# A change to a kernel

A Trainium2 kernel in raw Bass. Each change is traced through the code before it is run; then its result is given, and at the end why.

## The inputs

From the reference program:

~~~python
kernel_name = 'mk_gnn_preln_d2_gnn_r8_b230d1'
~~~

The reference program's inputs, by name, type and shape:

~~~text
x: float32 [6250, 256]
src: int32 [100000]
dst: int32 [100000]
edge_type_64: int32 [100000]
L0_gnn_w_in: float32 [256, 256]
L0_gnn_b_in: float32 [256]
L0_gnn_ln1_g: float32 [2, 256]
L0_gnn_ln1_b: float32 [2, 256]
L0_gnn_ln2_g: float32 [2, 256]
L0_gnn_ln2_b: float32 [2, 256]
L0_gnn_wq: float32 [2, 256, 256]
L0_gnn_bq: float32 [2, 256]
L0_gnn_wk: float32 [2, 256, 256]
L0_gnn_bk: float32 [2, 256]
L0_gnn_wv: float32 [2, 256, 256]
L0_gnn_bv: float32 [2, 256]
L0_gnn_wo: float32 [2, 256, 256]
L0_gnn_bo: float32 [2, 256]
L0_gnn_w1: float32 [2, 256, 1024]
L0_gnn_b1: float32 [2, 1024]
L0_gnn_w2: float32 [2, 1024, 256]
L0_gnn_b2: float32 [2, 256]
L1_gnn_query_emb: float32 [256]
L1_gnn_Wq: float32 [256, 256]
L1_gnn_bq: float32 [256]
L1_gnn_Wk: float32 [256, 256]
L1_gnn_bk: float32 [256]
L1_gnn_Wv: float32 [256, 256]
L1_gnn_bv: float32 [256]
L1_gnn_rel_w: float32 [64, 64]
L1_gnn_Wo: float32 [256, 256]
L1_gnn_bo: float32 [256]
L1_gnn_gamma: float32 [256]
L1_gnn_beta: float32 [256]
~~~

## The kernel

This version passes the check below. Parts that the changes do not touch are left out, as marked.

~~~python
from contextlib import ExitStack, nullcontext
import numpy as np
import concourse.bass as bass
from concourse import mybir
F32 = mybir.dt.float32
I32 = mybir.dt.int32
BF16 = mybir.dt.bfloat16
ALU = mybir.AluOpType
ACT = mybir.ActivationFunctionType
AX_X = mybir.AxisListType.X
P = 128
N = 6250
E = 100000
D = 256
F = 1024
NB = -(-N // P)
NPAD = NB * P
KD = D // P
KF = F // P
EP = -(-E // P)
EPAD = EP * P
CH = 4
CPS = 6
W = CH * CPS
KMAX = NB + E // W
HB = 17
NHB = EP // HB // 2
TYPES = 64
GROUPS = W * TYPES // 512
CLASSES = 64
SKIP = 8191
BIG = 3e38
EPS = 1e-5
# ... lines 34 to 39 stand in the diff
RING = 4
SETTLED = []
DEPTH = 3
SCATTER_LAG = 5
STORE_LAG = 5
def settle(eng):
    eng.sem_inc(SETTLED[0], 1)
class Steps:
    def __init__(self, eng, sem, base=0):
        self.eng, self.sem, self.base, self.n = eng, sem, base, 0
    def __call__(self, ins):
        self.n += 1
        ins.then_inc(self.sem, 1)
        self.eng.wait_ge(self.sem, self.base + self.n)
class Passed:
    def __init__(self, eng, semaphore, by=1):
        self.eng, self.semaphore, self.by = eng, semaphore, by
        self.count = eng.alloc_register()
        eng.reg_mov(self.count, 0)
    def wait(self):
        self.eng.reg_add(self.count, self.count, self.by)
        self.eng.wait_ge(self.semaphore, self.eng.snap(self.count, min_val=1))
def pick(eng, which, do, choices=(0, 1)):
    if isinstance(which, int):
# ... lines 64 to 69 left out
    with eng.If(which < choices[half]):
        pick(eng, which, do, choices[:half])
        eng.nop()
    with eng.Else():
        pick(eng, which, do, choices[half:])
        eng.nop()
def build(nc, x, src, dst, edge_type_64, w, out):
    with ExitStack() as ctx:
# ... lines 78 to 91 left out
        kv_dram = [dram(f"kv_dram{l}", [N, 2 * D]) for l in range(3)]
        rec_dram = [dram("rec_dram0", [NB, P, REC])] + [dram(f"rec_dram{l}", [NB, P, 4 * D]) for l in (1, 2)]
        kv = sb("kv", [P, 2 * W, 2 * D])
        arena = kv[:].rearrange("p a b -> p (a b)")
        used = [0]
        def carve(n, dt=F32, shape=None):
            words = n if dt != BF16 else -(-n // 2)
            view = arena[:, used[0]:used[0] + words].bitcast(dt)[:, 0:n]
            used[0] += words
            assert used[0] <= 2 * W * 2 * D
            return view
        ident = sb("ident", [P, P])
# ... lines 104 to 138 left out
        rec_out = sb("rec_out", [P, OUT_RING, REC])
        scatter_to = sb("scatter_to", [P, RING], I32)
        idx = sb("idx", [P, 2, W], I32)
        meta = sb("meta", [P, META_RING, 2 * W])
# ... lines 143 to 148 left out
        prod = sb("prod", [P, D])
# ... lines 150 to 172 left out
        ps_acc = pb("ps_acc", [P, 512])
# ... lines 174 to 187 left out
        EW = EP + W
# ... lines 189 to 202 left out
        before = carve(CLASSES * NB)
# ... lines 204 to 241 left out
        def bias_load(at, row):
            return bias_rest[:, at:at + D], row.rearrange("(a n) -> a n", a=1).broadcast_to([3, D])
# ... lines 244 to 272 left out
        with nc.Block() as block:
            @block.sync
            def _(sp):
# ... lines 276 to 282 left out
                with sp.Fori(0, NHB) as i:
# ... lines 284 to 309 left out
            def _(act):
                act.wait_ge(t_ld_edges, 32)
                settle(act)
                with act.Fori(0, NHB) as i:
                    for u in range(2):
                        with act.If(i >= 1):
                            act.wait_ge(t_winst[u], 16 * i)
                            settle(act)
                        for n in range(2):
                            at = edge_i[:, bass.ds(n * EW + (i * 2 + u) * HB, 1)]
                            at = bass.AP(tensor=at.tensor, offset=at.offset, ap=[at.ap[0], [1, HB], [1, W]])
                            ins = nc.scalar.copy(window_sb[u][:, :, n * W:(n + 1) * W], at)
                        ins.then_inc(t_win, 1)
            @block.tensor
            def _(pe):
# ... lines 325 to 327 left out
                with pe.Fori(0, NHB) as i:
                    for u in range(2):
                        pe.wait_ge(t_oh, i * 2 + u + 2)
                        for t in range(HB):
                            mm = nc.tensor.matmul(ps_w[:, 0:NB], oh_lo[u][:, t, :], oh_hi[u][:, t, :], start=False,
                                                  stop=False, skip_group_check=True)
                        mm.then_inc(t_hist, 1)
# ... lines 335 to 346 left out
                nc.tensor.transpose(ps_t[0:NB, 0, :], deg_rank, ident[:]).then_inc(t_degT, 1)
            @block.vector
            def _(dve):
# ... lines 350 to 363 left out
                nc.vector.tensor_scalar(ident[:], iota_f[:], part_f[:], None, ALU.is_equal)
# ... lines 365 to 374 left out
                counted = Passed(dve, t_hist)
                with dve.Fori(0, NHB) as i:
                    for u in range(2):
                        with dve.If(i >= 1):
                            counted.wait()
                            settle(dve)
                        at = bass.ds((i * 2 + u) * HB, HB)
                        nc.vector.tensor_tensor(
                            oh_lo[u], iota_b.unsqueeze(1).broadcast_to([P, HB, P]),
                            lo_b[:, at].unsqueeze(2).broadcast_to([P, HB, P]), ALU.is_equal)
                        nc.vector.tensor_tensor(
                            oh_hi[u], iota_b[:, 0:NB].unsqueeze(1).broadcast_to([P, HB, NB]),
                            hi_b[:, at].unsqueeze(2).broadcast_to([P, HB, NB]), ALU.is_equal).then_inc(t_oh, 1)
# ... lines 388 to 440 left out
                ceil_div(b0[:, 2:3], b0[:, 0:1], CH)
                ceil_div(b0[:, 3:4], b0[:, 2:3], CPS)
                step(nc.vector.tensor_scalar(b0[:, 4:5], b0[:, 3:4], -1.0, -float(CPS), ALU.add, ALU.mult))
# ... lines 444 to 457 left out
        class Blocks:
            def __init__(self, eng):
                self.eng = eng
                self.chunks = eng.alloc_register()
                self.rounds = eng.alloc_register()
                eng.reg_mov(self.chunks, 0)
                eng.reg_mov(self.rounds, 0)
            def next(self, b):
                def word(c, lo, hi):
                    sl = slice(2 * b + c, 2 * b + c + 1) if isinstance(b, int) else bass.ds(2 * b + c, 1)
                    return self.eng.value_load(block_row[0:1, sl], min_val=lo, max_val=hi)
                last, earlier = word(0, 1, CPS), word(1, 0, KMAX)
                before = [self.eng.snap(reg, min_val=0, max_val=most)
                          for reg, most in ((self.chunks, KMAX * CPS), (self.rounds, KMAX))]
                self.eng.reg_add(self.chunks, self.chunks, earlier * CPS + last)
                self.eng.reg_add(self.rounds, self.rounds, earlier + 1)
                return last, before[0], earlier, before[1]
        def round_number(k):
            return nc.s_assert_within(k, 0, KMAX - 1, skip_runtime_bounds_check_because="a block has a round per W edges of its fullest node at most")
        def behind(b, lag):
            return nc.s_assert_within(b - lag, 0, NB - 1 - lag, skip_runtime_bounds_check_because="runs only where b is at least the lag")
        def one(parity):
            return slice(parity, parity + 1) if isinstance(parity, int) else bass.ds(parity, 1)
# ... lines 481 to 493 left out
        def transposes(to, of, done):
            for c in range(KD):
                mm = nc.tensor.transpose(to[:, c, :], of[:, c * P:(c + 1) * P], ident[:])
            mm.then_inc(done, 1)
        def bias(to, at):
            nc.tensor.matmul(to, ones_rows[:], bias_parts[:, at:at + to.shape[-1]], start=True, stop=False)
        def project(to, ofT, wt, at, cols=(0, D)):
            a, z = cols
            bias(to, at + a)
            for c in range(KD):
                mm = nc.tensor.matmul(to, ofT[:, c, :], wt[:, c, a:z], start=False, stop=(c == KD - 1))
            return mm
# ... lines 506 to 527 left out
        def exists(b):
            return not isinstance(b, int) or 0 <= b < NB
        with nc.Block() as block:
            @block.sync
            def _(sp):
                blocks = Blocks(sp)
                with sp.Fori(0, NB) as b:
                    _, _, earlier, before_b = blocks.next(b)
                    with sp.Fori(0, earlier + 1) as j:
                        k = round_number(before_b + j)
                        sp.wait_ge(p_slot, k + 1)
                        sp.dma_start(slot_index[bass.ds(k, 1)].rearrange("a p w -> p (a w)"),
                                     flat(idx[:, one(k % 2), :])).then_inc(p_slotst, 16)
                        sp.dma_start(slot_meta[bass.ds(k, 1)].rearrange("a p w -> p (a w)"),
                                     flat(meta[:, one(k % 2), :])).then_inc(p_slotst, 16)
# ... lines 543 to 545 left out
            def _(pool):
                def gather_x(b):
                    def do(u):
                        pool.indirect_dma_start(
                            rec_in[:, u, AT_X:AT_X + D], None, x,
                            bass.IndirectOffsetOnAxis(ap=scatter_to[:, u:u + 1], axis=0),
                            bounds_check=N - 1, oob_is_err=False).then_inc(p_x[u % 2], 16)
# ... lines 553 to 555 left out
                def scatter_kv(b):
                    def do(u):
                        pool.indirect_dma_start(
                            kv_dram[0], bass.IndirectOffsetOnAxis(ap=scatter_to[:, u:u + 1], axis=0),
                            rec_in[:, u, AT_K:AT_K + 2 * D], None, bounds_check=N - 1,
                            oob_is_err=False).then_inc(p_kvst[u % 2], 16)
# ... lines 562 to 564 left out
                def gather_windows(k):
                    def do(u):
                        pool.indirect_dma_start(
                            window[:, u, :], None, windows, bass.IndirectOffsetOnAxis(ap=window_at[:, u:u + 1], axis=0),
                            bounds_check=EPAD - 1, oob_is_err=False).then_inc(p_win, 16)
# ... lines 570 to 572 left out
                def iteration(b):
# ... lines 574 to 578 left out
                    with pool.Fori(0, earlier + 1) as j:
                        gather_windows(before_b + j + 1)
                    pool.nop()
# ... lines 582 to 584 left out
                iteration(0)
                iteration(1)
                with pool.Fori(2, NB - 1) as b:
                    iteration(b)
                iteration(NB - 1)
# ... lines 590 to 594 left out
                pool.wait_ge(p_win, pool.snap(blocks.rounds, min_val=1) * 16 + 16)
                settle(pool)
            @block.vector
            def _(dve):
                def number_nodes(b):
                    if not isinstance(b, int) or b >= RING:
# ... lines 601 to 626 left out
                def slots(b, earlier, before_b):
                    with dve.Fori(0, earlier + 1) as j:
# ... lines 629 to 632 left out
                        with dve.If(j < earlier):
# ... lines 634 to 636 left out
                        with dve.Else():
# ... lines 638 to 640 left out
                        with dve.If(k >= 2):
                            stored.wait()
                            settle(dve)
                        m = flat(meta[:, one(k % 2), :])
# ... lines 645 to 651 left out
                        nc.vector.tensor_scalar(flat(idx[:, one(k % 2), :]), index_f[:], float(SKIP), None,
# ... lines 653 to 655 left out
                    dve.nop()
                def iteration(b):
# ... lines 658 to 670 left out
                    if exists(b):
                        slots(b, earlier, before_b)
                        if not isinstance(b, int) or b < 2 * W:
                            nc.vector.tensor_copy(kv[:, one(b), :].rearrange("p a (z d) -> p (a z) d", d=D),
                                                  zeros_b[:].unsqueeze(1).broadcast_to([P, 2, D]))
                stored = Passed(dve, p_slotst, 32)
# ... lines 677 to 680 left out
                for b in range(RING - 1):
                    iteration(b)
                with dve.Fori(RING - 1, NB - 1) as b:
                    iteration(b)
                iteration(NB - 1)
                iteration(NB)
            @block.scalar
            def _(act):
                def record(b):
# ... lines 690 to 693 left out
                    if not isinstance(b, int) or b:
# ... lines 695 to 697 left out
                def iteration(b):
# ... lines 699 to 722 left out
                iteration(0)
                iteration(1)
                with act.Fori(2, NB) as b:
                    iteration(b)
                iteration(NB)
# ... lines 728 to 730 left out
            def _(pe):
                def iteration(b):
# ... lines 733 to 736 left out
                        pe.wait_ge(p_xnb, b)
                        transposes(ps_t2, xnb, p_tb)
                    if exists(b):
                        pe.wait_ge(p_taT, b + 1)
                        project(ps_w[:, 0:D], xnaT, w_in, B_IN).then_inc(p_h, 1)
                    if exists(b - 1):
                        pe.wait_ge(p_tbT, b)
                        if not isinstance(b, int) or b >= 2:
                            pe.wait_ge(p_rec, b - 1)
                            settle(pe)
                        project_qkv(0, xnbT, p_qkv)
                iteration(0)
                iteration(1)
# ... lines 750 to 760 stand in the diff
            H = HEADS[l]
            DH = D // H
            scale = 1.0 / float(np.sqrt(DH))
            typed = l == 2
            by_rec = 32 if l == 1 else 16
            kept = AT_K if l == 0 else AT_V
            s = dict(between, **{name: sem(f"l{l}_{name}") for name in moved_by_dma})
            if l:
                with nc.Block() as block:
# ... lines 770 to 776 stand in the diff
            chunks = kv[:].rearrange("p (r s) d -> p r s d", s=CH)
            def last_round(counts):
                last, chunks_before, earlier, rounds_before = counts
                return (round_number(rounds_before + earlier), chunks_before + earlier * CPS, last)
            def iterate(eng, iteration, peeled=DEPTH):
                whole = NB - 1 if typed else NB
                for b in range(peeled):
                    iteration(b)
                with eng.Fori(peeled, whole) as b:
                    iteration(b)
                for b in range(whole, NB + DEPTH):
                    iteration(b)
            def last_block(b):
                return isinstance(b, int) and b == NB - 1
            def next_round(k):
                return round_number(k + 1)
            def earlier_rounds(eng, counts, do):
                _, chunks_before, earlier, rounds_before = counts
                with eng.If(earlier > 0):
                    with eng.Fori(0, earlier) as j:
                        do(round_number(rounds_before + j), chunks_before + j * CPS, CPS)
                    eng.nop()
            with nc.Block() as block:
                @block.sync
                def _(sp):
# ... lines 802 to 812 stand in the diff
                            settle(sp)
                        sp.dma_start(flat(idx[:, one(k % 2), :]),
                                     slot_index[bass.ds(k, 1)].rearrange("a p w -> p (a w)")).then_inc(s["idx"], 16)
                        with sp.If(k >= META_RING):
                            scored.wait()
                            settle(sp)
                        with sp.If(k >= 1):
                            sp.wait_ge(s["meta"], 16 * k)
                            settle(sp)
                        sp.dma_start(flat(meta[:, one(k % META_RING), :]),
                                     slot_meta[bass.ds(k, 1)].rearrange("a p w -> p (a w)")).then_inc(s["meta"], 16)
                    def load_record(b):
                        def load(a, z, of):
                            sp.dma_start(flat(rec_in[:, one(b % RING), a:z]), of).then_inc(s["rec"], 16)
                        with sp.If(b >= RING):
                            released.wait()
                            settle(sp)
                        with sp.If(b >= 1):
                            sp.wait_ge(s["rec"], by_rec * b)
# ... lines 832 to 841 left out
                    with sp.Fori(0, NB) as b:
# ... lines 843 to 845 left out
                        with sp.If(earlier > 0):
                            with sp.Fori(0, earlier) as j:
                                load_slots(round_number(rounds_before + j + 1))
                            sp.nop()
                @block.gpsimd
                def _(pool):
                    summed, recorded = Passed(pool, s["summed"]), Passed(pool, s["recq"])
                    scattered, stored = Passed(pool, s["scat"], 16), Passed(pool, s["recst"], 16)
                    def scatter(b):
                        def do(u):
                            if typed:
# ... lines 857 to 859 left out
                            pool.indirect_dma_start(
                                to, bass.IndirectOffsetOnAxis(ap=scatter_to[:, u:u + 1], axis=0), of, None,
                                bounds_check=N - 1, oob_is_err=False).then_inc(s["scat"], 16)
                        recorded.wait()
                        settle(pool)
                        with pool.If(b >= 1) if not isinstance(b, int) else nullcontext():
                            scattered.wait()
                            settle(pool)
                        pick(pool, b % OUT_RING, do, range(OUT_RING))
                        if typed:
                            return
                        with pool.If(b >= 1) if not isinstance(b, int) else nullcontext():
                            stored.wait()
                            settle(pool)
                        pool.dma_start(rec_dram[l + 1][one(b)].rearrange("a p n -> p (a n)"),
# ... lines 875 to 888 stand in the diff
                                gather(c)
                            pool.nop()
                    blocks = Blocks(pool)
                    with pool.Fori(0, NB) as b:
                        counts = blocks.next(b)
# ... lines 894 to 902 stand in the diff
                        with pool.If(b >= SCATTER_LAG):
                            scatter(behind(b, SCATTER_LAG))
                            pool.nop()
                    for b in range(NB - SCATTER_LAG, NB):
                        scatter(b)
                    scattered.wait()
                    settle(pool)
                    if not typed:
                        stored.wait()
                        settle(pool)
                @block.vector
                def _(dve):
                    def chunk_of(k, c, z):
# ... lines 916 to 932 stand in the diff
                                at, at, rel_of(k, c).unsqueeze(2).broadcast_to([P, CH, H, DH]),
                                ALU.add).then_inc(s["relk"], 1)
                        def products(c):
                            if typed:
                                dve.wait_ge(s["relk"], chunk0 + c + 1)
                            at = chunk_of(k, c, 0)
# ... lines 939 to 966 stand in the diff
                    def rel_of(k, c):
                        at = slice(c * CH * TYPES, (c + 1) * CH * TYPES) if isinstance(c, int) else bass.ds(
# ... lines 969 to 974 stand in the diff
                        step(nc.vector.tensor_tensor(smw[:, 0:W * H].rearrange("p (s h) -> p s h", h=H),
                                                     scw.rearrange("p (s h) -> p s h", h=H), cap, ALU.min))
                        step(nc.vector.tensor_reduce(mrun[:, 0:H], smw.rearrange("p (s h) -> p h s", h=H), AX_X,
                                                     ALU.max))
                        view = smw.rearrange("p (s h) -> p s h", h=H)
                        nc.vector.tensor_tensor(view, view, mrun[:, 0:H].unsqueeze(1).broadcast_to([P, W + 1, H]),
                                                ALU.subtract).then_inc(s["to_exp"], 1)
                    def rescale(step, b, k):
                        dve.wait_ge(s["exped"], k + 1)
                        dve.wait_ge(s["acc"], k + b + 1)
                        alpha = exw[:, W * H:]
                        step(nc.vector.tensor_tensor(
                            acc_scaled[:].rearrange("p (h d) -> p h d", h=H), acc[:].rearrange("p (h d) -> p h d", h=H),
                            alpha.unsqueeze(2).broadcast_to([P, H, DH]), ALU.mult))
                        step(nc.vector.tensor_tensor(alpha, alpha, zrun[:, 0:H], ALU.mult))
                        nc.vector.tensor_reduce(zrun[:, 0:H], exw.rearrange("p (s h) -> p h s", h=H), AX_X,
                                                ALU.add).then_inc(s["scaled"], 1)
                    def weigh(k, chunk0, filled):
                        with dve.Fori(0, filled) as c:
                            at = chunk_of(k, c, 1).rearrange("p s (h d) -> p s h d", h=H)
                            wt = exw[:, bass.ds(c * (CH * H), CH * H)].rearrange("p (s h) -> p s h", h=H)
                            nc.vector.tensor_tensor(at, at, wt.unsqueeze(3).broadcast_to([P, CH, H, DH]),
                                                    ALU.mult).then_inc(s["weighted"], 1)
                        dve.nop()
                    def start(b):
                        dve.wait_ge(s["rec"], by_rec * (b + 1))
                        r = rec_in[:, one(b % RING), :]
                        step = Steps(dve, s["start"], b * (1 if typed else 2))
                        if typed:
                            nc.vector.memset(mrun[:], -1e37)
                            step(nc.vector.memset(zrun[:], 0.0))
                        else:
                            nc.vector.memset(zrun[:], 1.0)
                            step(nc.vector.tensor_tensor(prod[:], flat(r[:, :, AT_Q:AT_Q + D]), flat(r[:, :, AT_K:AT_K + D]), ALU.mult))
                            step(nc.vector.tensor_reduce(mrun[:, 0:H], prod[:].rearrange("p (h d) -> p h d", h=H),
                                                         AX_X, ALU.add))
                    def weight_sums(b, k):
                        step = Steps(dve, s["norm"], b * 2)
                        dve.wait_ge(s["scaled"], k + 1)
                        if typed:
# ... lines 1015 to 1019 left out
                    def finish(b, rounds):
# ... lines 1021 to 1024 left out
                        if typed:
                            ins.then_inc(s["mixed"], 1)
                            dve.wait_ge(s["mixed"], b + 1)
                            ins = nc.vector.scalar_tensor_tensor(
                                out=agg[:], in0=flat(rec_in[:, one(b % RING), AT_V:AT_V + D]), scalar=no_edge[:, one(b)],
                                in1=agg[:], op0=ALU.mult, op1=ALU.add)
                        ins.then_inc(s["agg"], 1)
                    def residual(b):
                        step = Steps(dve, s["residual"], b * 2)
                        dve.wait_ge(s["w"], b + 1)
                        step(nc.vector.tensor_tensor(h1[:], flat(rec_in[:, one(b % RING), AT_H:AT_H + D]),
                                                     ps_t2_w[:, D:2 * D],
                                                     ALU.add))
                        stats(step, 0, h1[:], s["var1"])
                    def second(b):
                        step = Steps(dve, s["second"], b * (1 if typed else 2))
# ... lines 1041 to 1050 stand in the diff
                            step(nc.vector.tensor_tensor(xna[:], xna[:], gamma[:], ALU.mult))
                            nc.vector.tensor_tensor(xnb[:], beta[:], x_in, ALU.add).then_inc(s["outx"], 1)
                            dve.wait_ge(s["outx"], b + 1)
                            nc.vector.tensor_tensor(flat(to[:, :, 0:D]), xna[:], xnb[:], ALU.add).then_inc(s["recq"], 1)
                            return
                        dve.wait_ge(s["f2"], b + 1)
                        if l == 0:
                            h = flat(to[:, :, AT_H:AT_H + D])
                            step(nc.vector.tensor_tensor(h, h1[:], ps_w[:, D:2 * D], ALU.add))
                            stats(step, 1, h, s["var2"])
                        else:
                            step(nc.vector.tensor_tensor(h1[:], h1[:], ps_w[:, D:2 * D], ALU.add))
                            x1 = flat(to[:, :, AT_X:AT_X + D])
# ... lines 1064 to 1072 left out
                    def iteration(b):
# ... lines 1074 to 1076 left out
                        if exists(b):
                            counts = blocks.next(b)
                            k, chunk0, filled = last_round(counts)
# ... lines 1080 to 1083 left out
                            def whole(k, chunk0, filled):
                                extra = Steps(dve, s["round"], dve.snap(extras, min_val=0))
                                scores(b, k, chunk0, filled)
                                maxima(extra, k, chunk0, filled)
                                rescale(extra, b, k)
                                weigh(k, chunk0, filled)
                                dve.reg_add(extras, extras, 4)
                            late = exists(b - 1)
                            earlier = counts[2]
                            if late:
                                settle(dve)
                                with dve.If(earlier > 0):
# ... lines 1096 to 1099 left out
                            def finish_late():
                                settle(dve)
                                with dve.If(earlier == 0):
                                    finish_last()
                            scores(b, k, chunk0, filled, finish_late if late else lambda: None)
                            second_part()
                            maxima(last, k, chunk0, filled)
                        else:
                            if exists(b - 1):
                                finish(b - 1, dve.snap(blocks.rounds, min_val=1))
                            second_part()
                        if exists(b - 1):
                            residual(b - 1)
                        if exists(b):
                            rescale(last, b, k)
                        if exists(b - 2) and not typed:
                            scales2(b - 2)
                        if exists(b - 1):
                            scales1(b - 1)
# ... lines 1119 to 1136 stand in the diff
                    def exp_round(k):
                        act.wait_ge(s["to_exp"], k + 1)
                        nc.scalar.activation(exw, smw, ACT.Exp, scale=scale).then_inc(s["exped"], 1)
                    def relation_rows(k):
                        act.wait_ge(s["meta"], 16 * (k + 1))
                        settle(act)
                        nc.scalar.copy(types[:], flat(meta[:, one(k % META_RING), W:2 * W])).then_inc(s["types"], 1)
                        act.wait_ge(s["typesT"], k + 1)
                        nc.scalar.copy(typesT, ps_types).then_inc(s["typesTs"], 1)
                        def away(g):
                            act.wait_ge(s["pairs"], k * GROUPS + g + 1)
                            nc.scalar.activation(onehotT[:, g, :], ps_pairs[g], ACT.Abs,
                                                 bias=minus_type[:]).then_inc(s["away"], 1)
# ... lines 1150 to 1163 left out
                    def start(b):
                        act.wait_ge(s["rec"], by_rec * (b + 1))
                        if not isinstance(b, int) or b:
                            act.wait_ge(s["agg"], b)
                            settle(act)
                        if typed:
# ... lines 1170 to 1187 left out
                    def normed2(b):
                        to = rec_out[:, one(b % OUT_RING), :]
# ... lines 1190 to 1208 left out
                    def record(b):
                        to = rec_out[:, one(b % OUT_RING), :]
# ... lines 1211 to 1213 left out
                    def iteration(b):
                        if exists(b - 2) and not typed:
                            feed_forward(b - 2)
                        if exists(b - 3) and not typed:
                            turn_normed(b - 3)
                        if exists(b - 2) and not typed:
                            hidden(b - 2)
                        if exists(b):
                            counts = blocks.next(b)
                            k, chunk0, filled = last_round(counts)
                            start(b)
                        if exists(b - 1):
                            turn_sums(b - 1)
                        if exists(b):
                            def whole(k, chunk0, filled):
# ... lines 1229 to 1235 stand in the diff
                            exp_round(k)
                        if exists(b - 2) and not typed:
                            act.wait_ge(s["var2"], b - 1)
                            deviation(1, s["sd2"])
                        if exists(b - 1):
                            act.wait_ge(s["var1"], b)
                            deviation(0, s["sd1"])
                        if exists(b - 2) and not typed:
                            normed2(b - 2)
                        if exists(b - 1):
                            normed1(b - 1)
# ... lines 1247 to 1253 stand in the diff
                    iterate(act, iteration)
                @block.tensor
                def _(pe):
                    def sums(k, chunk0, filled):
                        pe.wait_ge(s["scaled"], k + 1)
                        nc.tensor.matmul(ps_acc[:, 0:D], ident[:], acc_scaled[:], start=True, stop=False,
                                         skip_group_check=True)
                        with pe.Fori(0, filled) as c:
# ... lines 1262 to 1269 stand in the diff
                        pe.wait_ge(s["types"], k + 1)
                        nc.tensor.transpose(ps_types, types[:], ident_b[:]).then_inc(s["typesT"], 1)
                        if not isinstance(k, int):
                            pe.wait_ge(s["relrow"], GROUPS * k)
                        pe.wait_ge(s["typesTs"], k + 1)
                        for g in range(GROUPS):
                            for pair in range(4):
                                at = (g * 4 + pair) * P
                                mm = nc.tensor.matmul(ps_pairs[g][:, pair * P:(pair + 1) * P], select[:, at:at + P],
                                                      typesT, start=True, stop=True)
                            mm.then_inc(s["pairs"], 1)
                        for g in range(GROUPS):
                            pe.wait_ge(s["onehot"], k * GROUPS + g + 1)
                            for pair in range(4):
                                for part in range(3):
                                    mm = nc.tensor.matmul(ps_rel[g][:, pair * P:(pair + 1) * P],
                                                          onehotT[:, g, pair * P:(pair + 1) * P], rel_part[:, part, :],
                                                          start=(part == 0), stop=(part == 2))
                            mm.then_inc(s["relp"], 1)
# ... lines 1289 to 1297 left out
                    def feed_forward(b):
                        pe.wait_ge(s["xTs1"], b + 1)
                        if l == 1:
                            pe.wait_ge(s["wload"], 32)
                            settle(pe)
                        for f in range(KF):
                            to = ps_big[:, f // 4, (f % 4) * P:(f % 4 + 1) * P]
                            for c in range(KD):
                                mm = nc.tensor.matmul(to, w_1[:, c, f * P:(f + 1) * P], xnaT[:, c, :],
                                                      start=(c == 0), stop=(c == KD - 1))
                            if f % 4 == 3:
                                mm.then_inc(s["f1"], 1)
                    def feed_out(b):
                        to = ps_w[:, D:2 * D]
                        bias(to, B_2 + l * D)
                        for f in range(KF):
                            pe.wait_ge(s["g"], b * KF + f + 1)
                            mm = nc.tensor.matmul(to, gT[:, f, :], w_2[:, f, :], start=False, stop=(f == KF - 1))
                        mm.then_inc(s["f2"], 1)
# ... lines 1317 to 1319 left out
                    def next_qkv(b):
                        pe.wait_ge(s["xTs2"], b + 1)
                        if not isinstance(b, int) or b:
# ... lines 1323 to 1325 left out
                    def iteration(b):
                        if exists(b - 2) and not typed:
                            turn_hidden(b - 2)
                        if exists(b - 3) and not typed:
                            turn_normed(b - 3)
                        if exists(b - 2) and not typed:
# ... lines 1332 to 1334 left out
                        if exists(b - 2) and not typed:
                            feed_out(b - 2)
                        if exists(b - 3) and not typed:
                            pe.wait_ge(s["xTs2"], b - 2)
                            settle(pe)
                        if exists(b - 1):
                            project_sums(b - 1)
                        if exists(b - 3) and not typed:
                            next_qkv(b - 3)
                        if exists(b):
                            counts = blocks.next(b)
                            k, chunk0, filled = last_round(counts)
                            def whole(k, chunk0, filled):
                                if typed:
                                    relation_rows(next_round(k))
                                sums(k, chunk0, filled)
                            earlier_rounds(pe, counts, whole)
# ... lines 1352 to 1357 stand in the diff
                    iterate(pe, iteration)
        return locals()
_WEIGHTS = [
    "L0_gnn_w_in", "L0_gnn_b_in", "L0_gnn_ln1_g", "L0_gnn_ln1_b", "L0_gnn_ln2_g", "L0_gnn_ln2_b", "L0_gnn_wq",
    "L0_gnn_bq", "L0_gnn_wk", "L0_gnn_bk", "L0_gnn_wv", "L0_gnn_bv", "L0_gnn_wo", "L0_gnn_bo", "L0_gnn_w1",
    "L0_gnn_b1", "L0_gnn_w2", "L0_gnn_b2", "L1_gnn_query_emb", "L1_gnn_Wq", "L1_gnn_bq", "L1_gnn_Wk", "L1_gnn_bk",
    "L1_gnn_Wv", "L1_gnn_bv", "L1_gnn_rel_w", "L1_gnn_Wo", "L1_gnn_bo", "L1_gnn_gamma", "L1_gnn_beta",
]
def kernel(**inputs):
    import concourse.bacc as bacc
    from concourse.bass_utils import run_bass_kernel_spmd
    nc = bacc.Bacc("TRN2", target_bir_lowering=False, num_devices=1)
    arrays, aps = {}, {}
# ... lines 1371 to 1383 left out
    out = nc.dram_tensor("out", (N, D), F32, kind="ExternalOutput").ap()
# ... lines 1385 to 1387 left out
~~~

## The check

Each version is built for the chip and then run in the instruction-level simulator with its race detector on. The run must end, and the outputs must be finite and agree with the reference within bounds. A version can fail by a data race, a semaphore race, a deadlock, NaN or inf, wrong values, a read of memory that it has not written, or a refusal by the build. The simulator fills memory that was never written with NaN and refuses most reads of bytes that still belong to an earlier tile.

## Change 1, to the kernel above

~~~diff
--- before.py
+++ after.py
@@ -34,6 +34,8 @@
 REC = 5 * D
 AT_K, AT_V, AT_Q, AT_H, AT_X = (n * D for n in range(5))
 OUT_RING = 3
+LANDED = 16 * CH
+BESIDE = 2
 META_RING = 4
 assert EP == HB * NHB * 2 and NB == 49
 HEADS = [8, 8, 4]
@@ -750,11 +752,11 @@
                 with pe.Fori(2, NB) as b:
                     iteration(b)
                 iteration(NB)
-        moved_by_dma = ("idx", "meta", "kv0", "kv1", "rec", "recst", "scat", "wload")
+        moved_by_dma = ("idx", "meta", *(f"kv{c}" for c in range(CPS)), "rec", "recst", "scat", "wload")
         between = {name: sem(name) for name in (
             "mul", "score", "relk", "to_exp", "exped", "scaled", "weighted", "summed", "acc", "agg", "round", "start",
             "norm", "residual", "second", "scale1", "scale2", "aggT", "aggTs", "w", "var1", "sd1", "var2", "sd2", "rs1", "xn1", "xT1", "xTs1", "f1", "g", "f2", "rs2", "xn2", "xT2", "xTs2", "qkv", "recq", "types", "typesT", "typesTs", "pairs", "away", "onehot", "relp", "relrow", "outx", "mixed", "last",
-            "arrived")}
+            "used", "taken")}
         numbers = sorted(handle.num for handle in between.values())
         assert numbers[-1] - numbers[0] == len(numbers) - 1
         for l in range(3):
@@ -770,7 +772,7 @@
                     @block.gpsimd
                     def _(pool):
                         pool.sem_clear(range(numbers[0], numbers[-1] + 1))
-            kv_sem = [s["kv0"], s["kv1"]]
+            kv_sem = [s[f"kv{c}"] for c in range(CPS)]
             scw = sc[:, 0:W * H]
             smw = sm[:, 0:(W + 1) * H]
             exw = ex[:, 0:(W + 1) * H]
@@ -802,11 +804,11 @@
                     if l == 1:
                         sp.dma_start(w_1, w["L0_gnn_w1"][1].rearrange("(c p) n -> p c n", p=P)).then_inc(s["wload"], 16)
                         sp.dma_start(w_2, w["L0_gnn_w2"][1].rearrange("(c p) n -> p c n", p=P)).then_inc(s["wload"], 16)
-                    arrived, scored = Passed(sp, s["arrived"]), Passed(sp, s["scaled"])
+                    looked_up, scored = Passed(sp, s["to_exp"]), Passed(sp, s["scaled"])
                     released = Passed(sp, s["outx" if l else "var1"])
                     def load_slots(k):
                         with sp.If(k >= 2):
-                            arrived.wait()
+                            looked_up.wait()
                             settle(sp)
                         with sp.If(k >= 1):
                             sp.wait_ge(s["idx"], 16 * k)
@@ -875,14 +877,17 @@
                                        flat(rec_out[:, one(b % OUT_RING), kept:kept + 4 * D])).then_inc(s["recst"], 16)
                     def gather_round(u, k, filled):
                         def gather(c):
+                            pool.wait_ge(s["used"], k * CPS + c + 1)
+                            settle(pool)
+                            pool.wait_ge(s["taken"], k * CPS + c + 1)
+                            settle(pool)
                             for slot in range(c * CH, (c + 1) * CH):
                                 pool.indirect_dma_start(
                                     kv[:, u * W + slot, :], None, kv_dram[l],
                                     bass.IndirectOffsetOnAxis(ap=idx[:, u, slot:slot + 1], axis=0),
-                                    bounds_check=N - 1, oob_is_err=False).then_inc(kv_sem[u], 16)
-                        gather(0)
-                        for c in range(1, CPS):
-                            if isinstance(filled, int):
+                                    bounds_check=N - 1, oob_is_err=False).then_inc(kv_sem[c], 16)
+                        for c in range(CPS):
+                            if c == 0 or isinstance(filled, int):
                                 gather(c)
                                 continue
                             with pool.If(filled > c):
@@ -894,9 +899,6 @@
                         def gathers(k, _, filled):
                             pool.wait_ge(s["idx"], 16 * (k + 1))
                             settle(pool)
-                            with pool.If(k >= 2):
-                                summed.wait()
-                                settle(pool)
                             pick(pool, k % 2, lambda u: gather_round(u, k, filled))
                         earlier_rounds(pool, counts, gathers)
                         gathers(*last_round(counts))
@@ -916,17 +918,12 @@
                         return chunks[:, one((k % 2) * CPS + c), :, z * D:(z + 1) * D].rearrange("p a s d -> p (a s) d")
                     def scores(b, k, chunk0, filled, meanwhile=lambda: None):
                         q = flat(rec_in[:, one(b % RING), AT_Q:AT_Q + D]).unsqueeze(1).broadcast_to([P, CH, D])
-                        for u in range(2):
-                            dve.reg_add(sent[u], sent[u], ((k + 1 + u) % 2) * (filled * (16 * CH)))
-                        for u in range(2):
-                            dve.wait_ge(kv_sem[u], dve.snap(sent[u], min_val=0))
-                            settle(dve)
-                        nc.vector.memset(prod[:, 0:1], 0.0).then_inc(s["arrived"], 1)
                         if typed:
                             dve.wait_ge(s["relrow"], GROUPS * (k + 1))
                             settle(dve)
-                        else:
-                            dve.wait_ge(s["meta"], 16 * (k + 1))
+                        def landed(c):
+                            landings[c].wait()
+                            dve.sem_inc(s["taken"], 1)
                         def add_relation(c):
                             at = chunk_of(k, c, 0).rearrange("p s (h d) -> p s h d", h=H)
                             nc.vector.tensor_tensor(
@@ -939,28 +936,36 @@
                             nc.vector.tensor_tensor(at, at, q, ALU.mult).then_inc(s["mul"], 1)
                         def head_sums(c):
                             dve.wait_ge(s["mul"], chunk0 + c + 1)
-                            if typed:
-                                settle(dve)
+                            settle(dve)
                             nc.vector.tensor_reduce(
                                 scw[:, slice(c * CH * H, (c + 1) * CH * H) if isinstance(c, int) else
                                     bass.ds(c * (CH * H), CH * H)].rearrange("p (s h) -> p s h", h=H),
                                 chunk_of(k, c, 0).rearrange("p s (h d) -> p s h d", h=H), AX_X,
                                 ALU.add).then_inc(s["score"], 1)
-                        if typed:
-                            add_relation(0)
-                        else:
-                            products(0)
-                        meanwhile()
-                        settle(dve)
-                        with dve.If(filled > 1) if not isinstance(filled, int) else nullcontext():
-                            with dve.Fori(1, filled) as c:
-                                if typed:
+                        def next_chunk(c):
+                            landed(c)
+                            if typed:
+                                if c:
                                     products(c - 1)
-                                    add_relation(c)
-                                else:
-                                    products(c)
+                                add_relation(c)
+                            else:
+                                products(c)
+                            if c:
                                 head_sums(c - 1)
-                            dve.nop()
+                        next_chunk(0)
+                        for c in range(1, CPS):
+                            if isinstance(filled, int):
+                                next_chunk(c)
+                            else:
+                                with dve.If(filled > c):
+                                    next_chunk(c)
+                                    dve.nop()
+                                with dve.Else():
+                                    dve.sem_inc(s["taken"], 1)
+                                    dve.nop()
+                            if c == BESIDE:
+                                meanwhile()
+                                settle(dve)
                         if typed:
                             products(filled - 1)
                         head_sums(filled - 1)
@@ -969,6 +974,8 @@
                             c * (CH * TYPES), CH * TYPES)
                         return rel_rows[:, one(k % 2), at].rearrange("p a (s d) -> p (a s) d", d=TYPES)
                     def maxima(step, k, chunk0, filled):
+                        dve.wait_ge(s["meta"], 16 * (k + 1))
+                        settle(dve)
                         dve.wait_ge(s["score"], chunk0 + filled)
                         cap = flat(meta[:, one(k % META_RING), 0:W]).unsqueeze(2).broadcast_to([P, W, H])
                         nc.vector.tensor_copy(smw[:, W * H:], mrun[:, 0:H])
@@ -1041,10 +1048,13 @@
                         x_in = flat(rec_in[:, one(b % RING), AT_X:AT_X + D])
                         to = rec_out[:, one(b % OUT_RING), :]
                         if not isinstance(b, int) or b >= OUT_RING:
-                            scattered.wait()
-                            if not typed:
-                                stored.wait()
-                            settle(dve)
+                            with nullcontext() if isinstance(b, int) else dve.If(b >= OUT_RING):
+                                scattered.wait()
+                                settle(dve)
+                                if not typed:
+                                    stored.wait()
+                                    settle(dve)
+                                dve.nop()
                         nc.vector.tensor_copy(scatter_to[:, one(b % OUT_RING)], flat(node_rank[:, one(b), 0:1]))
                         if typed:
                             dve.wait_ge(s["xn1"], b + 1)
@@ -1119,18 +1129,23 @@
                         if exists(b):
                             weigh(k, chunk0, filled)
                             weight_sums(b, k)
-                    sent = [dve.alloc_register(f"l{l}_sent{u}") for u in range(2)]
                     extras = dve.alloc_register(f"l{l}_extras")
-                    for reg in (*sent, extras):
-                        dve.reg_mov(reg, 0)
+                    dve.reg_mov(extras, 0)
+                    landings = [Passed(dve, kv_sem[c], LANDED) for c in range(CPS)]
+                    dve.sem_inc(s["taken"], CPS)
                     scattered, stored = Passed(dve, s["scat"], 16), Passed(dve, s["recst"], 16)
                     blocks = Blocks(dve)
-                    iterate(dve, iteration, 2 + OUT_RING)
+                    iterate(dve, iteration)
                 @block.scalar
                 def _(act):
-                    def sum_out(k):
+                    def sum_out(k, filled):
                         act.wait_ge(s["summed"], k + 1)
                         nc.scalar.copy(acc[:], ps_acc[:, 0:D]).then_inc(s["acc"], 1)
+                        if not isinstance(filled, int):
+                            with act.If(filled < CPS):
+                                with act.Fori(filled, CPS):
+                                    act.sem_inc(s["used"], 1)
+                                act.nop()
                     def turn_sums(b):
                         act.wait_ge(s["aggT"], b + 1)
                         nc.scalar.copy(aggT[:], ps_t).then_inc(s["aggTs"], 1)
@@ -1229,7 +1244,7 @@
                                 if typed:
                                     relation_rows(next_round(k))
                                 exp_round(k)
-                                sum_out(k)
+                                sum_out(k, filled)
                             earlier_rounds(act, counts, whole)
                             if typed and not last_block(b):
                                 relation_rows(next_round(k))
@@ -1247,7 +1262,7 @@
                         if exists(b - 3) and not typed:
                             record(b - 3)
                         if exists(b):
-                            sum_out(k)
+                            sum_out(k, filled)
                     blocks = Blocks(act)
                     if typed:
                         relation_rows(0)
@@ -1262,8 +1277,9 @@
                             pe.wait_ge(s["weighted"], chunk0 + c + 1)
                             at = chunks[:, one((k % 2) * CPS + c), :, D:2 * D]
                             for slot in range(CH):
-                                nc.tensor.matmul(ps_acc[:, 0:D], ident[:], at[:, :, slot, :].rearrange(
+                                mm = nc.tensor.matmul(ps_acc[:, 0:D], ident[:], at[:, :, slot, :].rearrange(
                                     "p a d -> p (a d)"), start=False, stop=False, skip_group_check=True)
+                            mm.then_inc(s["used"], 1)
                         nc.tensor.matmul(ps_acc[:, 0:32], ident_b[:], zeros_b[:, 0:32], start=False, stop=True,
                                          skip_group_check=True).then_inc(s["summed"], 1)
                     def relation_rows(k):
@@ -1352,6 +1368,7 @@
                             if typed and not last_block(b):
                                 relation_rows(next_round(k))
                             sums(k, chunk0, filled)
+                    pe.sem_inc(s["used"], 2 * CPS)
                     blocks = Blocks(pe)
                     if typed:
                         relation_rows(0)
~~~

### Trace

**Step 1: the hunks.**
- Constants `LANDED = 16 * CH` = 64 and `BESIDE = 2`.
- Semaphores: `kv0..kv5` per layer replace `kv0`, `kv1`; `used` and `taken` replace `arrived`.
- `kv_sem` is indexed by chunk, not by buffer half.
- Sync: an `idx` reload now waits on `to_exp`.
- Gpsimd: each chunk's gather waits on `used` and `taken`; the wait on `summed` for k >= 2 is gone.
- Vector `scores`: per-chunk `landed`, an unrolled chunk chain, and `meanwhile` after chunk 2.
- `maxima` takes over the `meta` wait; `second` gets a runtime guard; peeling drops from 5 to 3.
- Scalar `sum_out(k, filled)` adds `used` increments; tensor `sums` increments `used` per chunk and starts it at 12.

**Step 2: semaphore set-up.** `between` grows by one name, and the DMA names from 8 to 12 per layer, 36 in all. That makes 86 in these groups against the 256 per core that the Trainium skill's architecture page gives; the earlier phases' count is not printed. `used` and `taken` lie inside the cleared contiguous range. Each layer seeds them afresh in its own block, in layers 1 and 2 after the clearing block. The per-layer `kv` semaphores need no clear because new ones are made for every `l`.

**Step 3: does the `used` arithmetic protect the chunk buffers?** Gpsimd waits for `k * CPS + c + 1`.
- Rounds 0 and 1 need 1 to 12, which `pe.sem_inc(s["used"], 2 * CPS)` supplies.
- Round 2 chunk 0 needs 13, the increment of round 0 chunk 0.
- Round 50 chunk 3 needs 304 = 12 + 48*6 + 4, so round 48 chunk 3.

The tensor increment rides on the fourth slot's matmul, and TensorE completes matmuls in program order. That matmul waited for `weighted`, which follows `exped`, `to_exp` and `score`, so vector use of K is over as well. For chunks past `filled`, scalar adds `CPS - filled` increments; each round contributes exactly 6.

**Step 4: can two producers of `used` overtake each other?** Take a last round with `filled` = 3. Tensor posts three, then `summed`. Scalar runs `act.wait_ge(s["summed"], k + 1)`, the copy, and three increments. The next round's tensor increments must not precede those.

The copy's `acc` increment alone would not order them, because the copy stands before the loop. A short round is always the last of its block, however, since earlier rounds pass the Python value `CPS`. The next round's `rescale` waits for `acc >= k + b + 1`; with rounds contributing k, that total needs one more increment per block. The body of `start` is partly left out, but block 0 round 0 already needs 1 before any `sum_out`, so the block's start supplies it. `start(b + 1)` is issued after `sum_out(k, filled)` on scalar. Tensor therefore reaches the new block's sums only after the three increments.

**Step 5: could the scalar increments run ahead of the `summed` wait?** Were that wait carried only by the copy in its engine queue, a sequencer increment could pass it. The printed wait is its own call, `act.wait_ge`, with no `settle` before the copy. How the builder attaches it is not shown. This remains the thinnest order in the change, without printed evidence of a fault.

**Step 6: can a `kv` wait be met by another round's DMAs?** Chunk c of one round posts 4 × 16 = 64, and `landings[c]` advances by 64 only in a branch that executes. The next round's gather of the same chunk waits for `taken`. Seed 6 covers round 0; round 1 chunk 0 needs 7, posted after round 0 chunk 0 landed. The Else arm also posts, so the count is 6 per round. All four DMAs must reach the full total, which suits the DMA page's rule that partial counts prove nothing. `dve.sem_inc(s["taken"], 1)` directly follows the wait, then gpsimd issues. No later increment can enter an outstanding wait.

**Step 7: `idx` and `meta`.** Reload k of `idx` overwrites the slot of round k-2. `looked_up` first waits for `to_exp >= 1`; that instruction follows every landing wait of round 0, so the gathers have read `idx`. The removed non-typed `meta` wait reappears in `maxima` before `cap` is read, with `settle`. Typed `scores` keeps its `relrow` wait. The removed memset of `prod` fed only `arrived`; `start` writes `prod` before reading it.

**Step 8: chunk order on vector.** For `filled` = 1: product 0, Else arms, `meanwhile`, then `head_sums(0)`. For `filled` = 6: product 1, sums 0, through to sums 5 at the end. `head_sums(c - 1)` waits for `mul >= chunk0 + c`, which products 0..c-1 supply. The typed chain adds relation c after product c-1, and the last product waits for `relk >= chunk0 + filled`. `score` gets exactly `filled` increments. Since `meanwhile()` stands outside the If/Else, `finish_late` is emitted once, whatever `filled` is.

**Step 9: is there a cycle?** Vector in block b waits for chunks 1 and 2 before a late `finish(b - 1)`. Their gathers need `taken` of round k-1 and `used` of round k-2. With `earlier == 0`, both belong to previous blocks and do not need this finish. With `earlier > 0`, the finish is handled in the branch before the earlier rounds.

`second(b - 2)` needs scatter b-5, which gpsimd issues after block b's gathers. Those need only `taken` of round k-1 and `used` of round k-2, already reachable when vector enters `second_part`. The later `to_exp` gate concerns round k-2, whose block's scatter precedes the gathers of round k. No loop closes.

**Step 10: shorter peeling.** The first runtime trip is b = 3 and calls `second(1)`. `dve.If(b >= OUT_RING)` skips 1 and 2; at 3 the wait is for 16, scatter 0. `Passed.wait` adds inside the If, so skipped trips do not count. Output slot 0 is thus protected before reuse. Conditions in omitted lines cannot be checked.

**Step 11: build demands.** Vector holds six landing registers in place of two. The Trainium skill does not state a register limit. No new tensor operand is introduced; `one((k % 2) * CPS + c)` takes a static c with the same shape.

**Step 12: weighing.** The riskiest new access is a gather into a chunk that tensor may still read; `mm.then_inc(s["used"], 1)` together with the `k * CPS + c + 1` wait closes it. The mixed producers of `used` are ordered through the block's `acc` increment. Residual doubt lies in wait attachment on scalar and in omitted guards. The forecast is a pass.

Verdict before the run: it passes the check (chance of passing: 76 in 100).

### Result

The version passed the check. It also gave the right result on a Trainium2 chip.

## Why change 1 passed

A near version failed with a semaphore race:

~~~text
SemaphoreRace: Pool (I-3115) waits for semaphore $202 used >= 19, which can be met by PE (I-6430) (incremented it to 19) and also by PE (I-6439) (incremented it to 21): on hardware the wait may pass after either.
~~~

From that version to this one:

~~~diff
--- before.py
+++ after.py
@@ -1139,7 +1139,12 @@
                 @block.scalar
                 def _(act):
-                    def sum_out(k):
+                    def sum_out(k, filled):
                         act.wait_ge(s["summed"], k + 1)
                         nc.scalar.copy(acc[:], ps_acc[:, 0:D]).then_inc(s["acc"], 1)
+                        if not isinstance(filled, int):
+                            with act.If(filled < CPS):
+                                with act.Fori(filled, CPS):
+                                    act.sem_inc(s["used"], 1)
+                                act.nop()
                     def turn_sums(b):
                         act.wait_ge(s["aggT"], b + 1)
@@ -1240,5 +1245,5 @@
                                     relation_rows(next_round(k))
                                 exp_round(k)
-                                sum_out(k)
+                                sum_out(k, filled)
                             earlier_rounds(act, counts, whole)
                             if typed and not last_block(b):
@@ -1258,5 +1263,5 @@
                             record(b - 3)
                         if exists(b):
-                            sum_out(k)
+                            sum_out(k, filled)
                     blocks = Blocks(act)
                     if typed:
@@ -1276,9 +1281,4 @@
                                     "p a d -> p (a d)"), start=False, stop=False, skip_group_check=True)
                             mm.then_inc(s["used"], 1)
-                        if not isinstance(filled, int):
-                            with pe.If(filled < CPS):
-                                with pe.Fori(filled, CPS):
-                                    pe.sem_inc(s["used"], 1)
-                                pe.nop()
                         nc.tensor.matmul(ps_acc[:, 0:32], ident_b[:], zeros_b[:, 0:32], start=False, stop=True,
                                          skip_group_check=True).then_inc(s["summed"], 1)
~~~

The place most easily broken is the count in `used`, which, after its seed of 12, two kinds of instruction raise: a matmul on completion (`mm.then_inc(s["used"], 1)`) and a bare `sem_inc` for chunks past `filled`. The near version made both on PE, with `pe.sem_inc(s["used"], 1)` right after the chunk loop. The Trainium skill's PSUM page states the rule: a sequencer instruction waits only for earlier ones to be dispatched, so its increment can fire while a matmul is still in flight. Program order on PE therefore did not order the two kinds.

The message fits: Pool waits for `used >= 19`, which is k = 3, c = 0 in `k * CPS + c + 1`; one PE increment reached 19 and another 21, and either could meet the wait. Likely one is a matmul and the other a bare increment; the message names only ids.

The passing version posts the filler from scalar, after `act.wait_ge(s["summed"], k + 1)`. `summed` rides on the round's closing matmul, and matmuls complete in order, so every matmul increment of `used` in that round has landed first. The next sums wait for `scaled`, behind `rescale`'s `dve.wait_ge(s["acc"], k + b + 1)`. By the count, that needs one `acc` increment per block beyond the copies, likely from scalar's partly unprinted `start`, which is issued after the filler.

The trace in hindsight. The forecast was right. Steps 3 to 5 decided it: completion-attached matmul increments, the `summed` wait before scalar's filler, and the `acc` wait before the next sums. Step 4 rested partly on left-out lines of `start`.

Step 8, "product 0, Else arms, meanwhile", is false: for `filled` = 1, two of the five Else arms precede `meanwhile` and three follow it. Step 9, "Those need only `taken` of round k-1 and `used` of round k-2", is false: the gathers also need `pool.wait_ge(s["idx"], 16 * (k + 1))`. Its claim about round k-2, "whose block's scatter precedes the gathers of round k", is false where both rounds belong to block b: the printed gpsimd loop issues a block's scatter after all of that block's gathers.

The pass settles, for the simulator, step 5's doubt about the wait, step 10's omitted guards and step 11's register demand. Step 9's branch for `earlier > 0` was taken from left-out lines. The correct chip run does not prove the order on every schedule.

To carry over. When a semaphore counts both matmul completions and bare filler increments, check that each filler follows a wait on the completion of the last counted matmul before it or of a later one, or an explicit drain of PE, and that the next matmul increments are ordered after the filler, or else that the increments which a wait did not count are ordered after that wait; program order on PE alone does not order a bare increment after the matmuls before it.
